# Deformable 3x3 convolution on normalised images, then a top-two expert layer

A Trainium2 kernel in raw Bass, and a series of changes to it. Each change is traced through the code, then its result is given.

The kernel treats 32 groups of 512 tokens in two phases. Phase A runs 36 pipelined steps: it loads and transposes each group, normalises it into a DRAM table, computes convolution offsets, and four steps after the group's transposes turns them into a set of sampling weights and table indices. Phase B gathers 36 taps per group in 18 pairs, blends corners, multiplies with the convolution weights, and lets the router and expert layers of the two preceding groups run between the pairs. Every engine has its own program of peeled steps, a `Fori` over a symbolic step and, except on gpsimd, closing steps, and only semaphore counts, most of them computed from the step number, order the engines. On the vector engine `Chain` counts its own small operations on `v_a` and `v_b`, so that an operation can wait for an earlier one of the same engine.

## The inputs

The reference program's inputs, by name, type and shape:

~~~text
x: float32 [4, 256, 64, 64]
L0_conv_weight: float32 [256, 256, 3, 3]
L0_conv_bias: float32 [256]
L0_conv_offset_w: float32 [18, 256, 3, 3]
L0_conv_offset_b: float32 [18]
L0_ffn_router_w: float32 [8, 256]
L0_ffn_w1: float32 [8, 256, 256]
L0_ffn_b1: float32 [8, 256]
L0_ffn_w2: float32 [8, 256, 256]
L0_ffn_b2: float32 [8, 256]
~~~

## The kernel

This version passes the check below. Parts that the changes do not touch are left out, as marked.

~~~python
import concourse.bass as bass
from concourse import mybir
from contextlib import ExitStack
B, C, HH, WW = 4, 256, 64, 64
NE, F = 8, 256
KK = 9
P = 128
CC = C // P
TOK = 512
TILES = TOK // P
ROWS = TOK // WW
GPI = HH * WW // TOK
G = B * GPI
TAPS = TILES * KK
PAIRS = TAPS // 2
HALF = TAPS // 2
SLOTS = KK
TY, TX, ENTRY = HH + 1, WW + 2, 2 * C
PY, PX = HH + 2, WW + 2
OC = 2 * KK
WI = HALF * 5
LAST_PAIR = [(KK * j + KK - 1) // 2 for j in range(TILES)]
C_BASE, C_ROW, C_IMG, C_IOTA, C_ID, C_SEL, C_END = 0, 72, 104, 136, 144, 272, 326
OM = 3 * 2 * OC
HR = ROWS // 2
A_L1 = 4
A_SOFT = A_L1 + 2
A_L2 = A_L1 + 3
A_INIT = 7
A_COMBT = 8
A_FIN = A_L2 + 16
def build(nc, x, conv_w, conv_b, off_w, off_b, router_w, w1, b1, w2, b2, const, out):
    f32, f32r, i32, u32 = mybir.dt.float32, mybir.dt.float32r, mybir.dt.int32, mybir.dt.uint32
    ALU, ACT, AX = mybir.AluOpType, mybir.ActivationFunctionType, mybir.AxisListType
    ds = bass.ds
    table = nc.dram_tensor("table", (B, TY, TX, 2, C), f32, kind="Internal").ap()
    table_flat = table.rearrange("b y x h (c o) -> (b y x h c) o", o=1)
    resid = nc.dram_tensor("resid", (G, P, TILES * C), f32, kind="Internal").ap()
    sets = nc.dram_tensor("sets", (G, 2, P, WI), f32, kind="Internal").ap()
    ctx = ExitStack()
    with ctx:
        def sb(name, shape, dt=f32):
            return ctx.enter_context(nc.sbuf_tensor(name, shape, dt))
        def sem(name):
            return ctx.enter_context(nc.semaphore(name))
        big = sb("big", [P, 2 * CC * PY * PX], f32r)
        NPAD = CC * PY * PX
        img_hi = big[:, 0:NPAD].rearrange("p (k y x) -> p k y x", k=CC, y=PY)
        img_lo = big[:, NPAD:2 * NPAD].rearrange("p (k y x) -> p k y x", k=CC, y=PY)
        NW = NE * 2 * 256
# ... lines 51 to 57 left out
        def tok4(s):
            return work[:, s:s + 1, :].rearrange("p s (j c) -> p (s j) c", j=TILES)
# ... lines 60 to 84 left out
        def sm(a, n):
            return small[:, a:a + n]
# ... lines 87 to 104 left out
        ps = ctx.enter_context(nc.psum_tensor("ps", [P, 8, 512], f32))
# ... lines 106 to 119 left out
        s_tnhi = sem("s_tnhi"); s_tnlo = sem("s_tnlo")
        s_rt = sem("s_rt"); s_lm = sem("s_lm"); s_ex = sem("s_ex"); s_comb = sem("s_comb")
        s_init = sem("s_init"); s_cT = sem("s_cT"); s_cTs = sem("s_cTs"); s_b2 = sem("s_b2"); s_b2d = sem("s_b2d")
        s_l1 = sem("s_l1"); s_g = sem("s_g"); s_hlo = sem("s_hlo"); s_l2 = sem("s_l2"); s_y2d = sem("s_y2d")
        s_f = sem("s_f"); s_fin = sem("s_fin"); s_out = [sem("s_out0"), sem("s_out1")]
        v_a = sem("v_a"); v_b = sem("v_b"); v_ev = sem("v_ev")
        s_apart = {e.engine: sem(f"s_apart_{n}") for n, e in (("pool", nc.gpsimd), ("dve", nc.vector), ("pe", nc.tensor))}
        block = ctx.enter_context(nc.Block())
        def after(e, s, v):
            if not isinstance(v, int) or v > 0:
                e.wait_ge(s, v)
        def wait_apart(e, s, v):
            e.wait_ge(s, v)
            if not isinstance(v, int):
                e.sem_inc(s_apart[e.engine], 1)
        class Chain:
            def __init__(self, e, s, start):
                self.e, self.s, self.start, self.n = e, s, start, 0
            def __call__(self, ins):
                self.n += 1
                ins.then_inc(self.s, 1)
            def wait(self, wait=None):
                (wait or type(self.e).wait_ge)(self.e, self.s, self.start + self.n)
        def splits():
            n_conv, n_off = KK * CC * C, KK * CC * OC
            def raw(a, n, w):
                return stage_w[:, a:a + n].rearrange("p (k n) -> p k n", n=w)
            def part(t, lo, w):
                return t[:, :, lo * w:(lo + 1) * w]
            cwv = cw[:, :, :, :].rearrange("p t k n -> p (t k) n")
            owv = ow[:, :, :, :, :, :].rearrange("p y k x h o -> p (y k x) (h o)")
            return [(raw(n_conv, n_off, OC), part(owv, 0, OC), part(owv, 1, OC)),
                    (raw(n_conv + n_off, CC * NE, NE), part(rw[:, :, :], 0, NE), part(rw[:, :, :], 1, NE)),
                    (raw(0, n_conv, C), part(cwv, 0, C), part(cwv, 1, C))]
        A_LAG = 4
        A_PEEL = A_LAG + 2
        A_STEPS = G + A_LAG
        ZEROS = 10
        @block.sync
        def _(sp):
            def load_x(i, q):
                b, g = i // GPI, i % GPI
                src = x.rearrange("b (k p) n -> b p k n", p=P)[ds(b, 1), :, :, ds(g * TOK, TOK)]
                sp.dma_start(xin[q], src.rearrange("a p k n -> (a p) k n")).then_inc(s_xin[q], 16)
            sp.dma_start(cst[:, :], const).then_inc(s_const, 16)
            load_x(0, 0)
            sp.dma_start(cbias, bass.AP(conv_b.tensor, 0, [[0, P], [1, C]])).then_inc(s_const, 16)
            sp.dma_start(b1_sb[:, :, :], b1).then_inc(s_const, 16)
            sp.dma_start(b2_sb[:, :], b2).then_inc(s_const, 16)
            load_x(1, 1)
            NC_, NO_ = KK * CC * C, KK * CC * OC
# ... lines 171 to 175 left out
            for b in range(B):
# ... lines 177 to 179 left out
                sp.dma_start(table[b, TY - 1, 1:1 + WW, 1, :], zero_sb[0:WW, 0:C]).then_inc(s_tabz, 16)
            def phase_a(i, q, has_load, has_store, has_set):
                if has_load:
                    sp.wait_ge(a_t1, i + 1)
                    load_x(i + 2, q)
                if has_store:
                    b, g = i // GPI, i % GPI
                    sp.wait_ge(a_xn, i + 1)
                    for r in range(2):
                        for h in range(2):
                            row = g * ROWS + r + 1 - h
                            dst = table[ds(b, 1), ds(row, TILES, 2), 1:1 + WW, h, :]
                            sp.dma_start(dst.rearrange("a j x c -> x (a j) c"),
                                         xnorm[q][r * WW:(r + 1) * WW, :, :]).then_inc(s_tab[q], 16)
                    sp.wait_ge(a_res, i + 1)
                    sp.dma_start(resid[ds(i, 1), :, :].rearrange("a p n -> (a p) n"),
                                 xres_out[q].rearrange("p j c -> p (j c)")).then_inc(s_res[q], 16)
                if has_set:
                    sp.wait_ge(a_set, i - A_LAG + 1)
                    sp.dma_start(sets[ds(i - A_LAG, 1), :, :, :].rearrange("a s p n -> p (a s) n"),
                                 set_out).then_inc(s_set, 16)
            for i in range(A_PEEL):
                phase_a(i, i % 2, True, True, i >= A_LAG)
            sp.wait_ge(s_cwhi, 3)
            sp.wait_ge(s_cwlo, 3)
            sp.dma_start(stage_e, w1).then_inc(s_stage, 16)
            with sp.Fori(A_PEEL // 2, G // 2 - 1) as two:
                for q in range(2):
                    phase_a(2 * two + q, q, True, True, True)
            for i in range(G - 2, A_STEPS):
                phase_a(i, i % 2, False, i < G, True)
            sp.wait_ge(s_set, 16 * G)
            for q in range(2):
                sp.wait_ge(s_res[q], 16 * (G // 2))
            def load_set(i, h):
                sp.dma_start(set_sb[h][:, :], sets[ds(i, 1), h, :, :].rearrange("a p n -> (a p) n")).then_inc(s_setl[h], 16)
            def load_resid(i):
                sp.dma_start(xres[:, :, :].rearrange("p j c -> p (j c)"),
                             resid[ds(i, 1), :, :].rearrange("a p n -> (a p) n")).then_inc(s_xr, 16)
            def store(i, c):
                b, g = i // GPI, i % GPI
                sp.wait_ge(s_fin, 2 * i + c + 1)
                dst = out[ds(b, 1), c * P:(c + 1) * P, ds(g * TOK, TOK)]
                sp.dma_start(dst.rearrange("a p n -> (a p) n"), ostage[:, c, :]).then_inc(s_out[c], 16)
            load_set(0, 0)
            load_set(0, 1)
            load_resid(0)
            def phase_b(i, samp_, prev, tail, next_, first=False):
                if samp_ and prev:
                    sp.wait_ge(s_acc, 6 * PAIRS * i)
                    load_set(i, 1)
                    sp.wait_ge(s_ev, TILES * i)
                    load_resid(i)
                if tail:
                    for c in range(CC):
                        store(i - 2, c)
                if first:
                    sp.wait_ge(s_ehi, 1)
                    sp.wait_ge(s_elo, 1)
                    sp.dma_start(stage_e, w2).then_inc(s_stage, 16)
                if next_:
                    sp.wait_ge(s_acc, 6 * (PAIRS * i + PAIRS // 2))
                    load_set(i + 1, 0)
            phase_b(0, True, False, False, True, True)
            phase_b(1, True, True, False, True)
            with sp.Fori(2, G - 1) as i:
                phase_b(i, True, True, True, True)
            phase_b(G - 1, True, True, True, False)
            phase_b(G, False, True, True, False)
            phase_b(G + 1, False, False, True, False)
            for c in range(CC):
                sp.wait_ge(s_out[c], 16 * G)
        @block.gpsimd
        def _(pool):
# ... lines 254 to 259 left out
            pool.wait_ge(s_const, 16 * 5)
            def phase_a(i, q, first):
                pool.wait_ge(a_xt, i + 1)
                if not first:
                    pool.wait_ge(s_res[q], 8 * (i - q))
                pool.tensor_tensor(xres_out[q], xtok[q],
                                   cbias.rearrange("p (a c) -> p a c", a=1).broadcast_to([P, TILES, C]),
                                   ALU.add).then_inc(a_res, 1)
            for i in range(2):
                phase_a(i, i, True)
            with pool.Fori(1, G // 2) as two:
                for q in range(2):
                    phase_a(2 * two + q, q, False)
            pool.wait_ge(s_tabz, 16 * 4 * B)
            for q in range(2):
# ... lines 275 to 277 left out
            def gathers(i, first):
                for n in range(TAPS):
                    if not first or n >= SLOTS:
                        wait_apart(pool, s_acc, 6 * (PAIRS * i + (n - SLOTS) // 2 + 1))
                    if n % HALF == 0:
                        wait_apart(pool, s_setl[n // HALF], 16 * (i + 1))
                    at = 4 * HALF + n % HALF
                    pool.indirect_dma_start(
                        out=work[:, n % SLOTS, :], out_offset=None, in_=table_flat,
                        in_offset=bass.IndirectOffsetOnAxis(
                            ap=set_sb[n // HALF][:, at:at + 1].bitcast(u32), axis=0),
                    ).then_inc(s_gath[n % SLOTS], 16)
            gathers(0, True)
            with pool.Fori(1, G) as i:
                gathers(i, False)
        @block.scalar
        def _(act):
# ... lines 295 to 297 left out
            act.wait_ge(s_const, 16 * 5)
            def phase_a(i, q, has_t1, has_t2, has_oc):
                if has_t1:
                    act.wait_ge(a_t1, i + 1)
                    if not isinstance(i, int) or i >= 2:
                        act.wait_ge(a_res, i - 1)
                    act.activation(xtok[q], ps[:, 0:2, :].rearrange("p b (j c) -> p (b j) c", c=C), ACT.Copy).then_inc(a_xt, 1)
                if has_t2:
                    act.wait_ge(a_t2, i)
                    row = 1 + ((i - 1) % GPI) * ROWS
                    for k in range(CC):
                        ins = act.activation(img_hi[:, k, ds(row, ROWS), 1:1 + WW],
                                             bank(2 + k).rearrange("p (r x) -> p r x", r=ROWS), ACT.Copy)
                    ins.then_inc(a_hi, 1)
                if has_t1:
                    act.wait_ge(a_ve, i + 1)
                    act.activation(std, var_eps, ACT.Sqrt).then_inc(a_std, 1)
                if has_oc:
                    act.wait_ge(a_oc, i - 2)
                    if not isinstance(i, int) or i >= 4:
                        act.wait_ge(a_ot, i - 3)
                    act.activation(offs_sb.rearrange("p (h r) x -> p h (r x)", h=2), ps[0:OM, 4:6, 0:HR * PX],
                                   ACT.Identity, bias=obias[:, 0:1]).then_inc(a_os, 1)
                if has_t1:
                    act.wait_ge(a_nb, i + 1)
                    if not isinstance(i, int) or i >= 2:
                        act.wait_ge(s_tab[q], 32 * (i - q))
                        act.wait_ge(a_t2, i - 1)
                    for j in range(TILES):
                        ins = act.activation(xnorm[q][:, j, :], xtok[q][:, j, :], ACT.Identity,
                                             bias=shift[:, j:j + 1], scale=rstd[:, j:j + 1])
                    ins.then_inc(a_xn, 1)
            for i in range(A_PEEL):
                phase_a(i, i % 2, True, i >= 1, i >= 3)
            with act.Fori(A_PEEL // 2, G // 2) as two:
                for q in range(2):
                    phase_a(2 * two + q, q, True, True, True)
            for i in range(G, G + 3):
                phase_a(i, i % 2, False, i == G, True)
            def first_corner(i, m, first):
                for q in range(2):
                    n = 2 * m + q
                    h, at = n // HALF, 4 * (n % HALF)
                    if q == 0 and m % (PAIRS // 2) == 0:
                        act.wait_ge(s_setl[h], 16 * (i + 1))
                    act.wait_ge(s_gath[n % SLOTS], 16 * (TILES * i + n // SLOTS + 1))
                    if q == 0 and not (first and m < 2):
                        act.wait_ge(s_sT, PAIRS * i + m - 1)
                    ins = act.activation(samp[:, m % 2, q, :], work[:, n % SLOTS, 0:C], ACT.Copy,
                                         scale=set_sb[h][:, at:at + 1])
                ins.then_inc(s_mul, 1)
            def experts(g, a):
                gpos = not isinstance(g, int) or g > 0
                c = a - A_FIN - 1
                if c in (0, 1):
                    act.wait_ge(s_f, 2 * g + c + 1)
                    if gpos:
                        act.wait_ge(s_out[c], 16 * g)
# ... lines 356 to 359 left out
                if a == 2:
                    act.wait_ge(s_nb, g + 1)
                    for j in range(TILES):
                        ins = act.activation(tn[:, j, :], x1[:, j, :], ACT.Identity,
                                             bias=shift[:, j:j + 1], scale=rstd[:, j:j + 1])
                    ins.then_inc(s_tn, 1)
# ... lines 366 to 382 left out
                if a == A_COMBT + 1:
                    act.wait_ge(s_cT, g + 1)
                    act.wait_ge(s_init, g + 1)
                    act.activation(combT, ps[0:NE, 7, :], ACT.Copy).then_inc(s_cTs, 1)
            def phase_b(i, samp_, prev, tail, next_, first=False):
                for m in range(PAIRS):
                    if samp_:
                        if m + 1 < PAIRS:
                            first_corner(i, m + 1, first)
                        elif next_:
                            first_corner(i + 1, 0, False)
                        act.wait_ge(s_sT, PAIRS * i + m + 1)
                        if not (first and m < 2):
                            act.wait_ge(s_conv, PAIRS * i + m - 1)
                        act.activation(sT_hi[:, m % 2, :, :, :].rearrange("p q k n -> p (q k n)"),
                                       bank(m % 2), ACT.Copy).then_inc(s_shi, 1)
                    if first and m in (4, 10):
                        act.wait_ge(s_stage, 16 * (1 + m // 10))
                        hi = (w1h, w2h)[m // 10]
                        act.activation(hi.rearrange("p e k n -> p (e k n)"), stage_e, ACT.Copy).then_inc(s_ehi, 1)
                    if tail:
                        experts(i - 2, m + PAIRS)
                    if prev:
                        experts(i - 1, m)
            first_corner(0, 0, True)
            phase_b(0, True, False, False, True, True)
            phase_b(1, True, True, False, True)
            phase_b(2, True, True, True, True)
            with act.Fori(3, G - 1) as i:
                phase_b(i, True, True, True, True)
            phase_b(G - 1, True, True, True, False)
            phase_b(G, False, True, True, False)
            phase_b(G + 1, False, False, True, False)
        @block.vector
        def _(dve):
            for n, (raw, hi, lo) in enumerate(splits()):
                dve.wait_ge(s_cwhi, n + 1)
                dve.tensor_tensor(lo, raw, hi.bitcast(f32), ALU.subtract).then_inc(s_cwlo, 1)
            dve.wait_ge(s_const, 16 * 5)
            def pairs_of(t):
                v = t.rearrange("p (n s) -> p n s", s=2)
                return v[:, :, 0], v[:, :, 1]
            NA_IDX = 17
            def coords(i, ch):
# ... lines 427 to 429 left out
                py, px = pairs_of(pos)
                ch(dve.scalar_tensor_tensor(py, by, cst[:, ds(C_ROW + i, 1)], oy, ALU.add, ALU.add))
                ch(dve.tensor_tensor(px, bx, ox, ALU.add)); ch.wait()
                ch(dve.tensor_scalar(pos, pos, -2.0, float(HH + 1), ALU.max, ALU.min)); ch.wait()
                ch(dve.tensor_copy(flr_i, pos)); ch.wait()
                ch(dve.tensor_copy(flr, flr_i)); ch.wait()
                ch(dve.tensor_tensor(gt, flr, pos, ALU.is_gt)); ch.wait()
                ch(dve.tensor_tensor(flr, flr, gt, ALU.subtract)); ch.wait()
                ch(dve.tensor_scalar(clp, flr, -1.0, float(HH - 1), ALU.max, ALU.min))
                ch(dve.tensor_tensor(w_hi1, pos, flr, ALU.subtract)); ch.wait()
                cy, cx = pairs_of(clp)
                ch(dve.tensor_tensor(gt, flr, clp, ALU.is_equal))
                ch(dve.scalar_tensor_tensor(t36, cy, float(TX), cx, ALU.mult, ALU.add)); ch.wait()
                ch(dve.tensor_tensor(w_hi1, w_hi1, gt, ALU.mult)); ch.wait()
                ch(dve.tensor_tensor(w_lo0, gt, w_hi1, ALU.subtract))
# ... lines 445 to 448 left out
                wv = set_out[:, :, 0:4 * HALF].rearrange("p s (n c) -> p s n c", c=4)
                def two(t):
                    return t.rearrange("p (s n) -> p s n", s=2)
                ch(dve.tensor_tensor(wv[:, :, :, 3], two(y1), two(x1_), ALU.mult)); ch.wait()
                for c, (wy, wx) in enumerate(((y0, x0_), (y1, x0_), (y0, x1_))):
                    ch(dve.tensor_tensor(wv[:, :, :, c], two(wy), two(wx), ALU.mult))
                dve.tensor_scalar(set_out[:, :, 4 * HALF:5 * HALF].bitcast(i32), two(t36),
                                  cst[:, ds(C_IMG + i, 1)], float(ENTRY), ALU.add, ALU.mult).then_inc(a_set, 1)
            def phase_a(i, q, has_t1, has_t2, has_idx, done):
                ch = Chain(dve, v_a, done)
                if has_t1:
                    dve.wait_ge(a_xt, i + 1)
                    for j in range(TILES):
                        ch(dve.bn_stats(stats[:, j, :], xtok[q][:, j, :]))
                    ch.wait(wait_apart)
                    for j in range(TILES):
                        ch(dve.bn_aggr(mv[:, j, :], stats[:, j, :]))
                    ch.wait()
                    dve.tensor_scalar(var_eps, mv[:, :, 1], 1e-6, None, ALU.add).then_inc(a_ve, 1)
                if has_t2:
                    dve.wait_ge(a_hi, i)
                    row = 1 + ((i - 1) % GPI) * ROWS
                    for k in range(CC):
                        ins = dve.tensor_tensor(img_lo[:, k, ds(row, ROWS), 1:1 + WW],
                                                bank(2 + k).rearrange("p (r x) -> p r x", r=ROWS),
                                                img_hi[:, k, ds(row, ROWS), 1:1 + WW].bitcast(f32), ALU.subtract)
                    ins.then_inc(a_lo, 1)
                if has_t1:
                    dve.wait_ge(a_std, i + 1)
                    ch(dve.reciprocal(rstd, std)); ch.wait()
                    dve.scalar_tensor_tensor(shift, mv[:, :, 0], -1.0, rstd, ALU.mult, ALU.mult).then_inc(a_nb, 1)
                if has_idx:
                    coords(i - A_LAG, ch)
                assert ch.n == T1N * has_t1 + NA_IDX * has_idx, ch.n
            T1N = 2 * TILES + 1
            STEP = NA_IDX + T1N
            for i in range(A_PEEL):
                phase_a(i, i % 2, True, i >= 1, i >= A_LAG, T1N * i + NA_IDX * max(i - A_LAG, 0))
            with dve.Fori(A_PEEL // 2, G // 2) as two:
                for q in range(2):
                    phase_a(2 * two + q, q, True, True, True, STEP * (2 * two + q) - NA_IDX * A_LAG)
            for i in range(G, A_STEPS):
                phase_a(i, i % 2, False, i == G, True, STEP * G - NA_IDX * A_LAG + NA_IDX * (i - G))
            def corner(i, m, c):
                done = 6 * (PAIRS * i + m)
                if c == 1:
                    dve.wait_ge(s_mul, PAIRS * i + m + 1)
                for q in range(2):
                    n = 2 * m + q
                    at = 4 * (n % HALF) + c
                    if c > 1:
                        dve.wait_ge(s_acc, done + 2 * (c - 2) + q + 1)
                    dve.scalar_tensor_tensor(samp[:, m % 2, q, :], work[:, n % SLOTS, c * C:(c + 1) * C],
                                             set_sb[n // HALF][:, at:at + 1], samp[:, m % 2, q, :],
                                             ALU.mult, ALU.add).then_inc(s_acc, 1)
            def samples_low(i, m):
                dve.wait_ge(s_shi, PAIRS * i + m + 1)
                dve.tensor_tensor(sT_lo[:, m % 2, :, :, :].rearrange("p q k n -> p (q k n)"), bank(m % 2),
                                  sT_hi[:, m % 2, :, :, :].rearrange("p q k n -> p (q k n)").bitcast(f32),
                                  ALU.subtract).then_inc(s_slo, 1)
            def evacuate(i, j):
                dve.wait_ge(s_conv, PAIRS * i + LAST_PAIR[j] + 1)
                if j == 0:
                    dve.wait_ge(s_xr, 16 * (i + 1))
                    after(dve, s_init, i)
                dve.tensor_tensor(x1[:, j, :], ps[:, 2 + j % 2, 0:C], xres[:, j, :], ALU.add).then_inc(v_ev, 1)
                dve.wait_ge(v_ev, TILES * i + j + 1)
                dve.tensor_tensor(x1[:, j, :], ps[:, 2 + j % 2, C:2 * C], x1[:, j, :], ALU.add).then_inc(s_ev, 1)
            def hidden_low(g, u):
                e_, fc = u // 2, u % 2
                dve.wait_ge(s_g, 16 * g + u + 1)
                dve.tensor_tensor(h_lo[:, e_ % 2, fc, :], hfull[:, u % 2, :], h_hi[:, e_ % 2, fc, :].bitcast(f32),
                                  ALU.subtract).then_inc(s_hlo, 1)
            def add_expert(g, s):
                e_, half = s // 2, s % 2
                dve.wait_ge(s_l2, 16 * g + s + 1)
                if s < 2:
                    dve.wait_ge(s_init, g + 1)
                    dve.wait_ge(s_comb, g + 1)
                elif s < 4:
                    dve.wait_ge(s_b2d, 2 * g + half + 1)
                for jj in range(2):
                    j = 2 * half + jj
                    ins = dve.scalar_tensor_tensor(acc[:, j, :], ps[:, 6, jj * C:(jj + 1) * C], comb[:, j, e_:e_ + 1],
                                                   acc[:, j, :], ALU.mult, ALU.add)
                ins.then_inc(s_y2d, 1)
            def add_bias(g, h):
                dve.wait_ge(s_b2, 2 * g + h + 1)
                dve.wait_ge(s_y2d, 16 * g + h + 1)
                dve.tensor_tensor(acc[:, 2 * h:2 * h + 2, :], bank(7).rearrange("p (j c) -> p j c", c=C),
                                  acc[:, 2 * h:2 * h + 2, :], ALU.add).then_inc(s_b2d, 1)
            NB_STEP = 32
            def bc(t):
                return t.rearrange("p (j a) -> p j a", a=1).broadcast_to([P, TILES, NE])
            def short_steps(g, a, r, ch):
                if a == 1:
# ... lines 545 to 548 left out
                    if r == 2:
                        ch.wait()
                        dve.tensor_scalar(var_eps, mv[:, :, 1], 1e-5, None, ALU.add).then_inc(s_ve, 1)
                if a == 2:
                    if r == 1:
# ... lines 554 to 558 left out
                if a == A_SOFT - 1:
                    if r == 1:
                        dve.wait_ge(s_rt, g + 1)
                        ch(dve.tensor_reduce(lg, ps[:, 7, 0:TILES * 2 * NE].rearrange("p (j h e) -> p j e h", j=TILES, h=2),
                                             AX.X, ALU.add))
                    if r == 2:
                        ch.wait()
                        ch(dve.tensor_reduce(mx[:, :], lg, AX.X, ALU.max))
                    if r == 3:
                        ch.wait()
                        dve.tensor_tensor(lm, lg, bc(mx[:, :]), ALU.subtract).then_inc(s_lm, 1)
                if a == A_SOFT:
                    if r == 1:
                        dve.wait_ge(s_ex, g + 1)
                        ch(dve.tensor_reduce(ssum[:, :], ex, AX.X, ALU.add))
                    if r == 2:
                        ch.wait()
# ... lines 576 to 579 left out
                    if r == 4:
                        ch.wait(wait_apart)
                        for j in range(TILES):
                            ch(dve.max(top[:, j, :], pr[:, j, :]))
                if a == A_SOFT + 1:
                    if r == 1:
                        ch.wait(wait_apart)
                        for j in range(TILES):
                            ch(dve.max_index(topi[:, j, :], top[:, j, :], pr[:, j, :]))
                        ch(dve.tensor_tensor(s2[:, :], top[:, :, 0], top[:, :, 1], ALU.add))
                    if r == 2:
                        ch.wait()
                        ch(dve.tensor_copy(topi_f, topi[:, :, 0:2]))
                        ch(dve.tensor_scalar(s2m[:, :], s2[:, :], 1e-12, None, ALU.max))
                    if r == 3:
                        ch.wait()
# ... lines 596 to 607 left out
                    if r == 5:
                        ch.wait()
                        dve.tensor_tensor(comb, eq1, eq2, ALU.add).then_inc(s_comb, 1)
            def phase_b(i, samp_, prev, tail, first=False):
                g = i - 1
                if prev:
                    ch = Chain(dve, v_b, NB_STEP * g)
                def late(a):
                    return [(n, b) for n, b, on in ((i - 2, a + PAIRS, tail), (g, a, prev)) if on]
                for m in range(PAIRS):
                    for c in (1, 2, 3):
                        if samp_:
                            corner(i, m, c)
                        if prev:
                            short_steps(g, m, c, ch)
                    if samp_ and m >= 1:
                        samples_low(i, m - 1)
                    elif prev and m == 0:
                        samples_low(g, PAIRS - 1)
                    if prev:
                        short_steps(g, m, 4, ch)
                    if first and m in (5, 11):
                        hi, lo = ((w1h, w1l), (w2h, w2l))[m // 11]
                        dve.wait_ge(s_ehi, 1 + m // 11)
                        dve.tensor_tensor(lo.rearrange("p e k n -> p (e k n)"), stage_e,
                                          hi.rearrange("p e k n -> p (e k n)").bitcast(f32), ALU.subtract).then_inc(s_elo, 1)
                    if prev and m == A_L1:
                        dve.wait_ge(s_tnhi, g + 1)
                        dve.tensor_tensor(tnT_lo[:, :, :], ps[:, 4:6, :], tnT_hi[:, :, :].bitcast(f32),
                                          ALU.subtract).then_inc(s_tnlo, 1)
                    if prev and m == A_INIT:
                        if tail:
                            dve.wait_ge(s_f, 2 * g)
                        dve.tensor_tensor(acc, x1, tn, ALU.add).then_inc(s_init, 1)
                    for n, a in late(m):
                        if 0 <= a - A_L1 - 2 < 16:
                            hidden_low(n, a - A_L1 - 2)
                    if prev:
                        short_steps(g, m, 5, ch)
                    if prev and m in (A_COMBT + 2, A_COMBT + 3):
                        add_bias(g, m - A_COMBT - 2)
                    for n, a in late(m):
                        if 0 <= a - A_L2 - 1 < 16:
                            add_expert(n, a - A_L2 - 1)
                    if samp_ and m - 3 in LAST_PAIR[:3]:
                        evacuate(i, LAST_PAIR.index(m - 3))
                    if prev and m == 0:
                        evacuate(g, TILES - 1)
                        dve.wait_ge(s_ev, TILES * (g + 1))
                        for j in range(TILES):
                            ch(dve.bn_stats(stats[:, j, :], x1[:, j, :]))
                if prev:
                    assert ch.n == NB_STEP, ch.n
            phase_b(0, True, False, False, True)
            phase_b(1, True, True, False)
            with dve.Fori(2, G) as i:
                phase_b(i, True, True, True)
            phase_b(G, False, True, True)
            phase_b(G + 1, False, False, True)
        @block.tensor
        def _(pe):
            pe.wait_ge(s_const, 16 * 5)
            def phase_a(i, q, has_t1, has_t2, has_oc, has_ot):
                if has_t1:
                    pe.wait_ge(s_xin[q], 8 * (i - q) + 16)
                    if not isinstance(i, int) or i >= 1:
                        pe.wait_ge(a_xt, i)
                    for j in range(TILES):
                        for k in range(CC):
                            at = (j % 2) * C + k * P
                            ins = pe.transpose(ps[:, j // 2, at:at + P], xin[q][:, k, j * P:(j + 1) * P], ident)
                    ins.then_inc(a_t1, 1)
                if has_oc:
                    pe.wait_ge(a_lo, min(i - 1, G) if isinstance(i, int) else i - 1)
                    if not isinstance(i, int) or i >= 4:
                        pe.wait_ge(a_os, i - 3)
                    row = ((i - 3) % GPI) * ROWS
                    for half in range(2):
                        n = 0
                        for ty in range(3):
                            for k in range(CC):
                                for img in (img_hi, img_lo):
                                    ins = pe.matmul(ps[0:OM, 4 + half, 0:HR * PX],
                                                    ow[:, ty, k, :, :, :].rearrange("p x h o -> p (x h o)"),
                                                    img[:, k, ds(row + ty + half * HR, HR), :].rearrange("p r x -> p (r x)"),
                                                    start=n == 0, stop=n == 11)
                                    n += 1
                    ins.then_inc(a_oc, 1)
                if has_t2:
                    pe.wait_ge(a_xn, i)
                    if not isinstance(i, int) or i >= 2:
                        pe.wait_ge(a_lo, i - 1)
                    for j in range(TILES):
                        for k in range(CC):
                            ins = pe.transpose(ps[:, 2 + k, j * P:(j + 1) * P], xnorm[1 - q][:, j, k * P:(k + 1) * P], ident)
                    ins.then_inc(a_t2, 1)
                if has_ot:
                    wait_apart(pe, a_os, i - 3)
                    if not isinstance(i, int) or i >= 5:
                        wait_apart(pe, a_set, i - 4)
                    for r in range(ROWS):
                        j, at = r // 2, (r % 2) * WW
                        for tx in range(3):
                            ins = pe.matmul(ps[at:at + WW, 6, j * OC:(j + 1) * OC], offs_sb[:, r, tx:tx + WW],
                                            sel[:, tx, :], start=tx == 0, stop=tx == 2)
                    ins.then_inc(a_ot, 1)
            for i in range(A_PEEL):
                if i == 1:
                    pe.wait_ge(s_zero, ZEROS)
                    pe.wait_ge(s_cwlo, 3)
                phase_a(i, i % 2, True, i >= 1, i >= 3, i >= A_LAG)
            with pe.Fori(A_PEEL // 2, G // 2) as two:
                for q in range(2):
                    phase_a(2 * two + q, q, True, True, True, True)
            for i in range(G, A_STEPS):
                phase_a(i, i % 2, False, i == G, i < G + 3, True)
            pe.wait_ge(a_set, G)
            def transpose_pair(i, m, first):
                pe.wait_ge(s_acc, 6 * (PAIRS * i + m + 1))
                if not (first and m < 2):
                    pe.wait_ge(s_slo, PAIRS * i + m - 1)
                for q in range(2):
                    for k in range(CC):
                        at = (q * CC + k) * P
                        ins = pe.transpose(ps[:, m % 2, at:at + P], samp[:, m % 2, q, k * P:(k + 1) * P], ident)
                ins.then_inc(s_sT, 1)
            def conv_pair(i, m, first):
                pe.wait_ge(s_slo, PAIRS * i + m + 1)
                for q in range(2):
                    j, t = divmod(2 * m + q, KK)
                    if t == 0 and not (first and j < 2):
                        pe.wait_ge(s_ev, TILES * i + j - 1)
                    for k in range(CC):
                        begin, end = t == 0 and k == 0, t == KK - 1 and k == CC - 1
                        def high(start, stop):
                            return pe.matmul(ps[:, 2 + j % 2, :], sT_hi[:, m % 2, q, k, :], cw[:, t, k, :], start=start, stop=stop)
                        def low():
                            return pe.matmul(ps[:, 2 + j % 2, 0:C], sT_lo[:, m % 2, q, k, :], cw[:, t, k, 0:C], start=False, stop=False)
# ... lines 746 to 752 left out
            def hidden(g, u):
                e_, fc = u // 2, u % 2
                if not isinstance(g, int) or g > 0 or u >= 2:
                    pe.wait_ge(s_g, 16 * g + u - 1)
                if u == 0:
                    pe.wait_ge(s_tnlo, g + 1)
                n = 0
                for k in range(CC):
                    for w, t in ((w1h, tnT_hi), (w1h, tnT_lo), (w1l, tnT_hi)):
                        ins = pe.matmul(bank(4 + u % 2), w[:, e_, k, fc * P:(fc + 1) * P], t[:, k, :], start=n == 0, stop=n == 5)
                        n += 1
                ins.then_inc(s_l1, 1)
# ... lines 765 to 780 left out
            def before_conv(g, a):
                gpos = not isinstance(g, int) or g > 0
                if a == 3:
# ... lines 784 to 786 left out
                    for j in range(TILES):
                        for k in range(CC):
                            ins = pe.transpose(ps[:, 4 + k, j * P:(j + 1) * P], tn[:, j, k * P:(k + 1) * P], ident)
                    ins.then_inc(s_tnT, 1)
                if a == A_COMBT:
                    pe.wait_ge(s_comb, g + 1)
                    for j in range(TILES):
                        ins = pe.transpose(ps[0:NE, 7, j * P:(j + 1) * P], comb[:, j, :], ident)
# ... lines 795 to 797 left out
            def after_conv(g, a):
# ... lines 799 to 823 left out
                if c in (0, 1):
# ... lines 825 to 827 left out
                    for j in range(TILES):
                        ins = pe.transpose(ps[:, 6, j * P:(j + 1) * P], acc[:, j, c * P:(c + 1) * P], ident)
                    ins.then_inc(s_f, 1)
            def phase_b(i, samp_, prev, tail, first=False):
                for m in range(PAIRS):
                    if samp_:
                        transpose_pair(i, m, first)
                    if tail:
                        before_conv(i - 2, m + PAIRS)
                    if prev:
                        before_conv(i - 1, m)
                    if samp_ and m >= 1:
                        conv_pair(i, m - 1, first)
                    elif prev and m == 0:
                        conv_pair(i - 1, PAIRS - 1, False)
                    if tail:
                        after_conv(i - 2, m + PAIRS)
                    if prev:
                        after_conv(i - 1, m)
# ... lines 847 to 873 left out
def kernel(**inputs):
# ... lines 875 to 879 left out
    def chunked(w, n):
        w = w.reshape(w.shape[:-2] + (CC, P, n))
        return np.moveaxis(w, -2, 0).reshape(P, -1)
# ... lines 883 to 897 left out
    for name, v in laid.items():
        v = np.ascontiguousarray(v)
        arrays[f"in_{name}"] = v
        args.append(nc.dram_tensor(f"in_{name}", v.shape, mb.dt.from_np(v.dtype), kind="ExternalInput").ap())
    args.append(nc.dram_tensor("out_0", (B, C, HH * WW), mb.dt.float32, kind="ExternalOutput").ap())
# ... lines 903 to 906 left out
~~~

## The check

Each version is built for the chip and then run in the instruction-level simulator with its race detector on. The run must end, and the outputs must be finite and agree with the reference within bounds. A version can fail by a data race (a PSUM bank conflict among them), a semaphore race, a deadlock, NaN or inf, wrong values, a read of memory that it has not written, or a refusal by the build. The simulator fills memory that was never written with NaN and refuses most reads of bytes that still belong to an earlier tile.

## Change 1, to the kernel above

~~~diff
--- before.py
+++ after.py
@@ -407,8 +407,7 @@
             first_corner(0, 0, True)
             phase_b(0, True, False, False, True, True)
             phase_b(1, True, True, False, True)
-            phase_b(2, True, True, True, True)
-            with act.Fori(3, G - 1) as i:
+            with act.Fori(2, G - 1) as i:
                 phase_b(i, True, True, True, True)
             phase_b(G - 1, True, True, True, False)
             phase_b(G, False, True, True, False)
@@ -482,9 +481,9 @@
                 assert ch.n == T1N * has_t1 + NA_IDX * has_idx, ch.n
             T1N = 2 * TILES + 1
             STEP = NA_IDX + T1N
-            for i in range(A_PEEL):
-                phase_a(i, i % 2, True, i >= 1, i >= A_LAG, T1N * i + NA_IDX * max(i - A_LAG, 0))
-            with dve.Fori(A_PEEL // 2, G // 2) as two:
+            for i in range(A_LAG):
+                phase_a(i, i % 2, True, i >= 1, False, T1N * i)
+            with dve.Fori(A_LAG // 2, G // 2) as two:
                 for q in range(2):
                     phase_a(2 * two + q, q, True, True, True, STEP * (2 * two + q) - NA_IDX * A_LAG)
             for i in range(G, A_STEPS):
~~~

This folds the scalar engine's `phase_b(2, ...)` into its `Fori` and shortens the vector engine's phase A peel to `A_LAG` steps. Two things are to be checked: whether the waits in `experts` hold properly when the symbolic group is 0, and whether the vector loop's start count for `Chain` on `v_a`, and the waits in `coords`, are right at steps 4 and 5.

The scalar engine calls `phase_b` for 0 and 1, loops over 2 to 30, then calls 31, 32 and 33, each once. Trip 2 hands `experts` the group `i - 2` = 0 as a symbol, so `gpos` is true where an integer 0 made it false. The printed line it guards, `act.wait_ge(s_out[c], 16 * g)`, then asks for 0 and is met at once; no earlier store exists to protect. The `s_f` wait asks for 1 and 2, group 0's own transposes. Trip 3 asks `s_out[c]` for 16, group 0's store.

On the vector engine `T1N` is 9, `NA_IDX` 17 and `STEP` 26. Peeled steps 0 to 3 leave `v_a` at 36. The loop's start count is 26 * 4 - 68 = 36 at step 4 and 62 at step 5, which is 36 + 26. The printed waits in `coords` go through `ch`, so at step 4 they count on from 36 + 9 = 45. `coords` receives groups 0 and 1 and raises `a_set` to 1 and 2, which sync steps 4 and 5 ask for.

Verdict: it passes the check.

Result: the version passed the check.

## Change 2, on top of change 1

~~~diff
--- before.py
+++ after.py
@@ -152,7 +152,6 @@
                     (raw(n_conv + n_off, CC * NE, NE), part(rw[:, :, :], 0, NE), part(rw[:, :, :], 1, NE)),
                     (raw(0, n_conv, C), part(cwv, 0, C), part(cwv, 1, C))]
         A_LAG = 4
-        A_PEEL = A_LAG + 2
         A_STEPS = G + A_LAG
         ZEROS = 10
         @block.sync
@@ -198,12 +197,12 @@
                     sp.wait_ge(a_set, i - A_LAG + 1)
                     sp.dma_start(sets[ds(i - A_LAG, 1), :, :, :].rearrange("a s p n -> p (a s) n"),
                                  set_out).then_inc(s_set, 16)
-            for i in range(A_PEEL):
-                phase_a(i, i % 2, True, True, i >= A_LAG)
+            for i in range(A_LAG):
+                phase_a(i, i % 2, True, True, False)
             sp.wait_ge(s_cwhi, 3)
             sp.wait_ge(s_cwlo, 3)
             sp.dma_start(stage_e, w1).then_inc(s_stage, 16)
-            with sp.Fori(A_PEEL // 2, G // 2 - 1) as two:
+            with sp.Fori(A_LAG // 2, G // 2 - 1) as two:
                 for q in range(2):
                     phase_a(2 * two + q, q, True, True, True)
             for i in range(G - 2, A_STEPS):
@@ -327,9 +326,9 @@
                         ins = act.activation(xnorm[q][:, j, :], xtok[q][:, j, :], ACT.Identity,
                                              bias=shift[:, j:j + 1], scale=rstd[:, j:j + 1])
                     ins.then_inc(a_xn, 1)
-            for i in range(A_PEEL):
+            for i in range(A_LAG):
                 phase_a(i, i % 2, True, i >= 1, i >= 3)
-            with act.Fori(A_PEEL // 2, G // 2) as two:
+            with act.Fori(A_LAG // 2, G // 2) as two:
                 for q in range(2):
                     phase_a(2 * two + q, q, True, True, True)
             for i in range(G, G + 3):
@@ -523,7 +522,6 @@
                 dve.wait_ge(s_l2, 16 * g + s + 1)
                 if s < 2:
                     dve.wait_ge(s_init, g + 1)
-                    dve.wait_ge(s_comb, g + 1)
                 elif s < 4:
                     dve.wait_ge(s_b2d, 2 * g + half + 1)
                 for jj in range(2):
@@ -634,15 +632,15 @@
                         dve.wait_ge(s_tnhi, g + 1)
                         dve.tensor_tensor(tnT_lo[:, :, :], ps[:, 4:6, :], tnT_hi[:, :, :].bitcast(f32),
                                           ALU.subtract).then_inc(s_tnlo, 1)
-                    if prev and m == A_INIT:
-                        if tail:
-                            dve.wait_ge(s_f, 2 * g)
-                        dve.tensor_tensor(acc, x1, tn, ALU.add).then_inc(s_init, 1)
                     for n, a in late(m):
                         if 0 <= a - A_L1 - 2 < 16:
                             hidden_low(n, a - A_L1 - 2)
                     if prev:
                         short_steps(g, m, 5, ch)
+                    if prev and m == A_INIT:
+                        if tail:
+                            dve.wait_ge(s_f, 2 * g)
+                        dve.tensor_tensor(acc, x1, tn, ALU.add).then_inc(s_init, 1)
                     if prev and m in (A_COMBT + 2, A_COMBT + 3):
                         add_bias(g, m - A_COMBT - 2)
                     for n, a in late(m):
@@ -710,12 +708,12 @@
                             ins = pe.matmul(ps[at:at + WW, 6, j * OC:(j + 1) * OC], offs_sb[:, r, tx:tx + WW],
                                             sel[:, tx, :], start=tx == 0, stop=tx == 2)
                     ins.then_inc(a_ot, 1)
-            for i in range(A_PEEL):
+            for i in range(A_LAG):
                 if i == 1:
                     pe.wait_ge(s_zero, ZEROS)
                     pe.wait_ge(s_cwlo, 3)
-                phase_a(i, i % 2, True, i >= 1, i >= 3, i >= A_LAG)
-            with pe.Fori(A_PEEL // 2, G // 2) as two:
+                phase_a(i, i % 2, True, i >= 1, i >= 3, False)
+            with pe.Fori(A_LAG // 2, G // 2) as two:
                 for q in range(2):
                     phase_a(2 * two + q, q, True, True, True, True)
             for i in range(G, A_STEPS):
~~~

This peels only `A_LAG` phase A steps on the sync, scalar and tensor engines, moves the `acc` initialisation after `short_steps(g, m, 5, ch)`, and drops the `s_comb` wait from `add_expert`. Two things are to be checked: whether the `s_init` wait orders the write of `comb` before `add_expert` reads it, and whether steps 4 and 5 keep correct waits and counts inside the loops.

In pair 7 `short_steps(g, m, 5, ch)` issues `dve.tensor_tensor(comb, eq1, eq2, ALU.add)`, and the add into `acc` that raises `s_init` now follows it in the same FIFO queue. `add_expert(g, 0)` stands at `a` = 8 and waits for `s_init` at `g + 1`; s = 2 to 15 come later. The Trainium skill's Vector engine page finds one intervening vector op enough for a same-engine scalar read, and here the `acc` add intervenes and is itself waited for. So `comb` is written first, also in phase 32. `evacuate(i, 0)` still follows the add, and its `s_init` wait for `i` = `g + 1` protects `x1`.

Sync, scalar and tensor programs each peel 0 to 3 and loop from 4, so every step runs once. At step 4 `s_xin[0]` must be 48, loads 0, 2 and 4; `s_tab[0]` must be 128, two steps of 64. Step 5 asks the same of slot 1. The guards at 2 and 4 already hold for these integers. Of the printed guards `i >= 5` differs: step 4 now waits for `a_set` at 0, met at once. `a_ot` gets 28 + 4 = 32.

Verdict: it passes the check.

Result: the version passed the check.

## Change 3, on top of change 2

~~~diff
--- before.py
+++ after.py
@@ -406,7 +406,8 @@
             first_corner(0, 0, True)
             phase_b(0, True, False, False, True, True)
             phase_b(1, True, True, False, True)
-            with act.Fori(2, G - 1) as i:
+            phase_b(2, True, True, True, True)
+            with act.Fori(3, G - 1) as i:
                 phase_b(i, True, True, True, True)
             phase_b(G - 1, True, True, True, False)
             phase_b(G, False, True, True, False)
@@ -522,6 +523,7 @@
                 dve.wait_ge(s_l2, 16 * g + s + 1)
                 if s < 2:
                     dve.wait_ge(s_init, g + 1)
+                    dve.wait_ge(s_comb, g + 1)
                 elif s < 4:
                     dve.wait_ge(s_b2d, 2 * g + half + 1)
                 for jj in range(2):
@@ -632,15 +634,15 @@
                         dve.wait_ge(s_tnhi, g + 1)
                         dve.tensor_tensor(tnT_lo[:, :, :], ps[:, 4:6, :], tnT_hi[:, :, :].bitcast(f32),
                                           ALU.subtract).then_inc(s_tnlo, 1)
+                    if prev and m == A_INIT:
+                        if tail:
+                            dve.wait_ge(s_f, 2 * g)
+                        dve.tensor_tensor(acc, x1, tn, ALU.add).then_inc(s_init, 1)
                     for n, a in late(m):
                         if 0 <= a - A_L1 - 2 < 16:
                             hidden_low(n, a - A_L1 - 2)
                     if prev:
                         short_steps(g, m, 5, ch)
-                    if prev and m == A_INIT:
-                        if tail:
-                            dve.wait_ge(s_f, 2 * g)
-                        dve.tensor_tensor(acc, x1, tn, ALU.add).then_inc(s_init, 1)
                     if prev and m in (A_COMBT + 2, A_COMBT + 3):
                         add_bias(g, m - A_COMBT - 2)
                     for n, a in late(m):
~~~

This peels `phase_b(2, ...)` from the scalar engine's `Fori` again, restores the `s_comb` wait in `add_expert`, and moves the `acc` initialisation back ahead of `hidden_low`. Two things are to be checked: whether the scalar engine runs each `phase_b` step once with waits matching its group, and whether `add_expert` is ordered after the writes of both `comb` and `acc`.

The scalar engine calls `phase_b` for 0, 1 and 2, loops over 3 to 30, and closes with 31, 32 and 33. Each step occurs once. In call 2 the tail group is the integer 0, so `gpos` is false and no `s_out` wait is emitted; no store of an earlier group exists. Trip 3 has tail group 1 and asks `s_out[c]` for 16, the store of group 0. In its last pair call 2 runs `first_corner(3, 0, False)`, and trip 3 goes on with pair 1 of group 3, so `s_mul` rises 18 times per group, as `corner` counts it.

On the vector engine, pair 7 issues the add into `acc` with `s_init`, then `hidden_low`, then `comb` with `s_comb`. `add_expert(g, 0)` in pair 8 waits for `s_init` and `s_comb`, both at `g + 1`. For the last group both ask for 32, and phases 1 to 32 have raised each 32 times. Each buffer has its own completion count, so the read needs no corner or evacuation work between, which phase 32 does not have at that point. Both producers precede the waits in the same program.

Verdict: it passes the check.

Result: the version passed the check.

## Change 4, on top of change 2

~~~diff
--- before.py
+++ after.py
@@ -406,7 +406,8 @@
             first_corner(0, 0, True)
             phase_b(0, True, False, False, True, True)
             phase_b(1, True, True, False, True)
-            with act.Fori(2, G - 1) as i:
+            phase_b(2, True, True, True, True)
+            with act.Fori(3, G - 1) as i:
                 phase_b(i, True, True, True, True)
             phase_b(G - 1, True, True, True, False)
             phase_b(G, False, True, True, False)
@@ -632,15 +633,15 @@
                         dve.wait_ge(s_tnhi, g + 1)
                         dve.tensor_tensor(tnT_lo[:, :, :], ps[:, 4:6, :], tnT_hi[:, :, :].bitcast(f32),
                                           ALU.subtract).then_inc(s_tnlo, 1)
+                    if prev and m == A_INIT:
+                        if tail:
+                            dve.wait_ge(s_f, 2 * g)
+                        dve.tensor_tensor(acc, x1, tn, ALU.add).then_inc(s_init, 1)
                     for n, a in late(m):
                         if 0 <= a - A_L1 - 2 < 16:
                             hidden_low(n, a - A_L1 - 2)
                     if prev:
                         short_steps(g, m, 5, ch)
-                    if prev and m == A_INIT:
-                        if tail:
-                            dve.wait_ge(s_f, 2 * g)
-                        dve.tensor_tensor(acc, x1, tn, ALU.add).then_inc(s_init, 1)
                     if prev and m in (A_COMBT + 2, A_COMBT + 3):
                         add_bias(g, m - A_COMBT - 2)
                     for n, a in late(m):
~~~

This peels `phase_b(2, ...)` from the scalar engine's `Fori` again and moves the `acc` initialisation back ahead of `hidden_low` and `short_steps(g, m, 5, ch)`. Two things are to be checked: whether the waits before `add_expert` order its read of `comb` after that group's write in every `phase_b` call, and whether the scalar engine still runs each `phase_b` step exactly once.

In pair 7 the add into `acc` raises `s_init`, then `hidden_low(g, 1)` runs, then `short_steps(g, m, 5, ch)` writes `comb` and raises `s_comb`. `add_expert(g, 0)` in pair 8 reads `comb[:, j, e_:e_ + 1]` behind waits of its own on `s_l2` and `s_init` only, and `s_init` marks an op issued before `comb`. `s_l2` counts expert products scheduled from `A_L2` = 7, a pair before the tensor engine's printed `s_comb` wait at `A_COMBT` = 8.

In phases 1 to 31 `evacuate(i, 0)` follows in pair 7 and waits for its own `v_ev`, issued after `comb`, and pair 8's corners wait on `s_acc`. `phase_b(G, False, True, True)` has `samp_` false, so both are absent. For group 31 the wait for `s_init` at 32 leaves the read of `comb` unordered: a data race. `hidden_low(31, 2)` does stand between, and the Trainium skill's Vector engine page measures one intervening op to remove the stale read, so by that measurement a chip would not read stale values; the detector wants a wait.

The scalar engine runs 0, 1, 2, then 3 to 30, then 31 to 33, each once.

Verdict: it fails with a data race.

Result: the version failed with a data race.

~~~text
RaceCondition: Single-core race (core 0)
READ(small) without proper synchronization with prior op WRITE(small) which is DVE instruction #8053, but this READ is only synchronized with DVE instructions through #8052.
Prior Instruction I-4308 : DVE TensorTensor wait:S[v_b]>=1024 out=[dt.float32@small_set+272:[[320, 128], [1, 32]]] in=[dt.float32@small_set+208:[[320, 128], [1, 32]], dt.float32@small_set+240:[[320, 128], [1, 32]]] op=AluOpType.add  update:S[s_comb]++1
[cut]
~~~
